# A change to a kernel

A Trainium2 kernel in raw Bass. Each change is traced through the code before it is run; then its result is given, and at the end why.

## The inputs

From the reference program:

~~~python
kernel_name = 'mk_macaron_d1_jaxref_r8_23a6ed'
~~~

The reference program's inputs, by name, type and shape:

~~~text
L0_attn_x: float32 [8, 1024, 128]
L0_attn_ln_scale: float32 [128]
L0_attn_ln_bias: float32 [128]
L0_attn_W_hidden: float32 [128, 512]
L0_attn_b_hidden: float32 [512]
L0_attn_W_qk: float32 [128, 128]
L0_attn_b_qk: float32 [128]
L0_attn_os_weight: float32 [2, 128]
L0_attn_os_bias: float32 [2, 128]
L0_attn_W_out: float32 [256, 128]
L0_attn_b_out: float32 [128]
L0_ffn_gate_w: float32 [8, 128]
L0_ffn_gate_b: float32 [8]
L0_ffn_w1: float32 [8, 128, 176]
L0_ffn_b1: float32 [8, 176]
L0_ffn_w3: float32 [8, 128, 176]
L0_ffn_b3: float32 [8, 176]
L0_ffn_w2: float32 [8, 176, 128]
L0_ffn_b2: float32 [8, 128]
L0_ffn_sw1: float32 [128, 176]
L0_ffn_sb1: float32 [176]
L0_ffn_sw3: float32 [128, 176]
L0_ffn_sb3: float32 [176]
L0_ffn_sw2: float32 [176, 128]
L0_ffn_sb2: float32 [128]
~~~

## The kernel

This version passes the check below. Parts that the changes do not touch are left out, as marked.

~~~python
from contextlib import ExitStack
import numpy as np
import concourse.bass as bass
from concourse import mybir
F32 = mybir.dt.float32
F32R = mybir.dt.float32r
I32 = mybir.dt.int32
ALU = mybir.AluOpType
ACT = mybir.ActivationFunctionType
AX = mybir.AxisListType
B, N, D = 8, 1024, 128
E, H, HID = 8, 176, 256
P = 128
HALF = N // 2
TT = HALF // P
NR = E * H // P
NBL = -(-(E + 1) * H // P)
HW = NBL * P
KT = N // P
# ... lines 20 to 26 stand in the diff
C_LNS, C_LNB, C_BQK, C_BG = C_SB2 + 1, C_SB2 + 2, C_SB2 + 3, C_SB2 + 4
# ... lines 28 to 31 left out
class Count:
    def __init__(self, first, step=0, turn=None):
        self.first, self.step, self.turn = first, step, turn
    def __add__(self, k):
        return Count(self.first + k, self.step, self.turn)
    def __sub__(self, k):
        return self + -k
    def __mul__(self, k):
        return Count(self.first * k, self.step * k, self.turn)
    def mod(self, m):
        assert self.step % m == 0
        return self.first % m
def reach(eng, sem, count):
    if count.turn is None:
        if count.first > 0:
            eng.wait_ge(sem, count.first)
    else:
        assert count.first > 0
        eng.wait_ge(sem, count.turn * count.step + count.first)
class Chunk:
# ... lines 52 to 83 stand in the diff
        def sb(name, shape, dt=F32):
            return ctx.enter_context(nc.sbuf_tensor(name, shape, dt))
        def sem(name):
            return ctx.enter_context(nc.semaphore(name))
        ring = [ctx.enter_context(nc.psum_tensor(f"ring{k}", [P, HALF], F32)) for k in range(4)]
        rwb = ctx.enter_context(nc.psum_tensor("rwb", [P, HALF], F32))
        y = ctx.enter_context(nc.psum_tensor("y", [P, HALF], F32))
        tn = ctx.enter_context(nc.psum_tensor("tn", [P, HALF], F32))
        tp = ctx.enter_context(nc.psum_tensor("tp", [P, HALF], F32))
# ... lines 93 to 98 left out
        sel_sb = sb("sel_sb", [2 * E, E * H], F32R)
# ... lines 100 to 107 left out
        ident, before = const[:, 0:P], const[:, P:P + E * E]
# ... lines 109 to 116 stand in the diff
        mx, sm, rc = sb("mx", [P, TT]), sb("sm", [P, TT]), sb("rc", [P, TT])
        lg, ex, sc, bi = (sb(k, [P, TT, E]) for k in ("lg", "ex", "sc", "bi"))
        diff = sb("diff", [P, TT, E * E])
        gt, eq = sb("gt", [P, TT, E * E]), sb("eq", [P, TT, E * E])
# ... lines 121 to 123 left out
        rwt = [sb(f"rwt{k}", [3 * E, HALF], F32R) for k in range(2)]
# ... lines 125 to 130 left out
        axf = sb("axf", [P, HALF])
        ax_h, ax_l = sb("ax_h", [P, N], F32R), sb("ax_l", [P, N], F32R)
        scratch = sb("scratch", [P, 5 * N])
        qkf, kqt = scratch[:, 0:N], scratch[:, N:2 * N]
        vf, gate = scratch[:, 2 * N:3 * N], scratch[:, 3 * N:5 * N]
# ... lines 136 to 138 left out
        o_f, o_h, o_l = sb("o_f", [P, N]), sb("o_h", [P, N], F32R), sb("o_l", [P, N], F32R)
        w_loaded = [sem(f"w_loaded{k}") for k in range(9)]
        x_loaded = sem("x_loaded")
        stored = [sem(f"stored{k}") for k in range(2)]
# ... lines 143 to 153 stand in the diff
        ys_done, yt_done, x1_done = sem("ys_done"), sem("yt_done"), sem("x1_done")
        axf_done, axh_done, axl_done = sem("axf_done"), sem("axh_done"), sem("axl_done")
        item_done, item_read = sem("item_done"), sem("item_read")
        kqf_done, kq_hi, kq_lo = sem("kqf_done"), sem("kq_hi"), sem("kq_lo")
        vh_done, vl_done = sem("vh_done"), sem("vl_done")
        a_done, ah_done, al_done, av_done = sem("a_done"), sem("ah_done"), sem("al_done"), sem("av_done")
        og_read, oh_done, o_split = sem("og_read"), sem("oh_done"), sem("o_split")
        z_done, zs_done, zt_done, x2_done = sem("z_done"), sem("zs_done"), sem("zt_done"), sem("x2_done")
        def c(k):
            return col[:, k:k + 1]
        def half(t, h):
            return t[:, h * HALF:(h + 1) * HALF]
        def tile(t, k):
            return t[:, k * P:(k + 1) * P]
# ... lines 168 to 170 left out
        acc = [y, tp]
# ... lines 172 to 174 left out
        def _(sp):
# ... lines 176 to 208 left out
            for h in range(2):
                sp.wait_ge(x1_done, 4 * B - 1 + h)
                sp.dma_start(half(out_dram[B - 1], h), half(res, h)).then_inc(stored[h], 16)
            sp.wait_ge(x_loaded, 16 * (B + 1))
            for h in range(2):
                sp.wait_ge(stored[h], 16 * (B + 1))
        @block.tensor
        def _(pe):
            mm = nc.tensor.matmul
            def product(out, a_h, a_l, b_h, b_l, start=True, stop=True):
# ... lines 219 to 227 stand in the diff
                for k in range(TT):
                    last = nc.tensor.transpose(tile(tn, k), tile(xn, k), ident)
                last.then_inc(xt_done, 1)
            def logits(n):
                reach(pe, xl_done, n.r + 1)
                xh, xl = xt_h[n.r.mod(2)], xt_l[n.r.mod(2)]
                for k in range(TT):
                    last = product(tn[:, k * E:(k + 1) * E], tile(xh, k), tile(xl, k),
                                   ws_h[:, O_GW:O_GW + E], ws_l[:, O_GW:O_GW + E])
                last.then_inc(lg_done, 1)
            def turn_route(n):
                reach(pe, route_step, n.r * ROUTE_STEPS + ROUTE_STEPS)
                for k in range(TT):
                    last = nc.tensor.transpose(tile(tn, k), rw3[:, k, :], ident)
                last.then_inc(rt_done, 1)
# ... lines 243 to 256 left out
            def scores(b, m):
                h, j = divmod(m, KT)
                item = SIM0 + m
                if m in (0, KT // 2, KT):
                    reach(pe, kq_lo, b * 4 + {0: 2, KT // 2: 3, KT: 4}[m])
                reach(pe, item_read, b * RING + item - 3)
                product(ring[item % 4][:], tile(k_h, j), tile(k_l, j), half(q_h, h), half(q_l, h))\
                    .then_inc(item_done, 1)
            def values(b, m):
# ... lines 266 to 275 stand in the diff
                last.then_inc(av_done, 1)
            def project(b, h):
                reach(pe, o_split, b * 2 + h + 1)
                for k in range(2):
                    w = slice(O_OUT + k * D, O_OUT + (k + 1) * D)
                    last = product(zbank[h][:], ws_h[:, w], ws_l[:, w], half(o_h, k), half(o_l, k),
                                   start=(k == 0), stop=(k == 1))
                last.then_inc(z_done, 1)
            def turn_z(b, h):
                reach(pe, zs_done, b * 2 + h + 1)
# ... lines 286 to 292 stand in the diff
                for j in range(NBL):
                    n = ch.q * NBL + j
                    if j < 2 and before == "att":
                        reach(pe, item_read, att_b * RING + RING)
                    elif j < 2 and before is None:
                        pass
                    else:
                        reach(pe, g_done, n - 1)
# ... lines 301 to 319 stand in the diff
                    elif pending and before == "att":
# ... lines 321 to 337 stand in the diff
                turn_y(ch)
            def attention(b, last_chunk, pending, prep):
                q = last_chunk.q
# ... lines 341 to 373 left out
                for m in range(2 * KT):
# ... lines 375 to 379 left out
                    if m == 5:
# ... lines 381 to 392 stand in the diff
                project(b, 1)
# ... lines 394 to 413 stand in the diff
                act_fn(ex[:], lg[:], ACT.Exp).then_inc(e_done, 1)
            def copy_route(n):
                reach(act, rt_done, n.r + 1)
                reach(act, w2_done, n.q * NBL)
                act_fn(rwt[n.r.mod(2)][:], tn[0:3 * E, :], ACT.Copy).then_inc(rt_copied, 1)
            def up(ch, j, before):
                n = ch.q * NBL + j
                reach(act, w3_done, n + 1)
                if j < 2 and before == "att":
                    reach(act, a_done, ch.att_b * (2 * KT) + 2 * KT)
                else:
                    reach(act, g_done, n - 1)
                act_fn(u[n.mod(2)][:], ring[2 * n.mod(2)][:], ACT.Identity, bias=c(C_B3 + j))\
                    .then_inc(u_done, 1)
# ... lines 428 to 435 left out
            def high(ch, j, before=None):
                n = ch.q * NBL + j
                if j < NR:
                    reach(act, p_done, ch.q * NR + j + 1)
                else:
                    reach(act, s_done, n + 1)
                if j < 4 and before == "att":
                    reach(act, av_done, ch.att_b * (2 * KT) + 2 * KT)
                else:
                    reach(act, w2_done, n - 3)
                act_fn(p_h[n.mod(4)][:], p[n.mod(2)][:], ACT.Copy).then_inc(hi_done, 1)
            def half_y(ch):
# ... lines 448 to 478 stand in the diff
                reach(act, z_done, b * 2 + h + 1)
# ... lines 480 to 484 left out
            def item(b, k):
                reach(act, item_done, b * RING + k + 1)
                bank = ring[k % 4]
                if k < 2:
                    reach(act, kqf_done, b * 4)
                    act_fn(half(qkf, k), bank[:], ACT.Silu, bias=c(C_BQK)).then_inc(item_read, 1)
                elif k < 2 + TT:
                    reach(act, vl_done, b * TT + k - 2 - 1)
# ... lines 493 to 499 stand in the diff
                reach(act, item_done, b * RING + SIM0 + m + 1)
                if m < 2:
                    reach(act, g_done, after_ffn(b))
                else:
                    reach(act, a_done, b * (2 * KT) + m - 1)
                act_fn(u[m % 2][:], ring[(SIM0 + m) % 4][:], ACT.Relu, scale=1.0 / N).then_inc(item_read, 1)
# ... lines 506 to 516 stand in the diff
                if pending:
                    half_y(last_chunk)
                for k in range(3 + TT, SIM0):
                    item(b, k)
                for m in range(2 * KT):
# ... lines 522 to 533 stand in the diff
                    act.wait_ge(w_loaded[k], 16)
                    act_fn(dst, src, ACT.Copy).then_inc(copies_done, 1)
# ... lines 536 to 543 stand in the diff
        def _(dve):
            v = nc.vector
            def sources(n):
                return {"xin": xin, "xa": xa, "xb": xb}[n.source]
# ... lines 548 to 553 stand in the diff
                        reach(dve, x_loaded, (n.b + 1) * 16)
                    if n.source == "xa":
# ... lines 556 to 604 stand in the diff
                at = n.r * ROUTE_STEPS
                if part == 0:
                    l3 = tn[:, 0:TT * E].rearrange("p (t e) -> p t e", e=E)
                    reach(dve, route_step, at)
                    reach(dve, lg_done, n.r + 1)
                    v.tensor_reduce(mx[:], l3, AX.X, ALU.max).then_inc(route_step, 1)
                    reach(dve, route_step, at + 1)
                    v.tensor_tensor(lg[:], l3, wide(mx), ALU.subtract).then_inc(route_step, 1)
                elif part == 1:
                    reach(dve, e_done, n.r + 1)
                    v.tensor_reduce(sm[:], ex[:], AX.X, ALU.add).then_inc(route_step, 1)
                    reach(dve, route_step, at + 3)
                    v.reciprocal(rc[:], sm[:]).then_inc(route_step, 1)
                elif part == 2:
                    reach(dve, route_step, at + 4)
                    v.tensor_tensor(sc[:], ex[:], wide(rc), ALU.mult).then_inc(route_step, 1)
                    reach(dve, route_step, at + 5)
# ... lines 622 to 636 stand in the diff
                    last.then_inc(route_step, 1)
                    v.tensor_tensor(rw3[:, :, E:2 * E], rw[:], rwh[:].bitcast(F32), ALU.subtract)\
                        .then_inc(route_step, 1)
            def product(ch, j, before):
                n = ch.q * NBL + j
                reach(dve, w1_done, n + 1)
                reach(dve, u_done, n + 1)
                if j < 4 and before == "att":
                    reach(dve, al_done, ch.att_b * (2 * KT) + 2 * KT)
                else:
                    reach(dve, s_done, n - 3)
                    done = ch.q * NR + max(j - 3, 0)
                    reach(dve, p_done, done)
                v.scalar_tensor_tensor(g[n.mod(4)][:], ring[2 * n.mod(2) + 1][:], c(C_B1 + j), u[n.mod(2)][:],
                                       ALU.add, ALU.mult).then_inc(g_done, 1)
# ... lines 652 to 657 left out
            def residual(ch):
                reach(dve, yt_done, ch.q + 1)
                src, dst = (xin, xa) if ch.ffn == 1 else (xb, res)
                if ch.ffn == 2:
                    reach(dve, stored[ch.half], ch.b * 16 + 16)
                else:
                    reach(dve, x2_done, ch.b * 2 + ch.half - 1)
                v.tensor_tensor(half(dst, ch.half), half(src, ch.half), tp[:], ALU.add).then_inc(x1_done, 1)
            def gate_o(b, h):
                reach(dve, av_done, b * (2 * KT) + (h + 1) * KT)
# ... lines 668 to 679 stand in the diff
                    reach(dve, oh_done, b * 2 + h + 1)
                    v.tensor_tensor(o_l[:], o_f[:], o_h[:].bitcast(F32), ALU.subtract).then_inc(o_split, 1)
            def residual_z(b, h):
# ... lines 683 to 722 stand in the diff
                w, bb = (C_KW, C_KB) if k % 2 == 0 else (C_QW, C_QB)
                v.tensor_scalar(half(kqt, k % 2), half(qkf, k // 2), c(w), c(bb), ALU.mult, ALU.add)\
                    .then_inc(kqf_done, 1)
                reach(dve, kqf_done, b * 4 + k + 1)
                v.tensor_copy(half((k_h, q_h)[k % 2], k // 2), half(kqt, k % 2)).then_inc(kq_hi, 1)
# ... lines 728 to 743 left out
            def attention(b, last_chunk, pending, prep):
# ... lines 745 to 754 left out
                for m in range(2 * KT):
# ... lines 756 to 758 left out
                    if m == 5:
                        norm(prep, 5)
                    if m == 5:
# ... lines 762 to 780 stand in the diff
                split_o(b, 1, 1)
                residual_z(b, 1)
            def prepare(n):
# ... lines 784 to 795 stand in the diff
                v.memset(rw3[:], 0.0).then_inc(split_done, 1)
# ... lines 797 to 814 left out
            link_chunks_and_run(dve, ffn, residual, attention, attention_rest,
                                prepare=prepare, prepare_att=prepare_att, start=start)
        @block.gpsimd
        def _(pool):
            gp = nc.gpsimd
            def low(ch, j):
                n = ch.q * NBL + j
# ... lines 822 to 860 stand in the diff
                hi, lo = ((k_h, k_l), (q_h, q_l))[k % 2]
                gp.tensor_tensor(half(lo, k // 2), half(kqt, k % 2), half(hi, k // 2).bitcast(F32),
                                 ALU.subtract).then_inc(kq_lo, 1)
# ... lines 864 to 868 left out
            def low_a(b, m):
                reach(pool, ah_done, b * (2 * KT) + m + 1)
# ... lines 871 to 878 stand in the diff
                low_kq(b, 1)
# ... lines 880 to 884 left out
# ... lines 885 to 894 stand in the diff
# ... lines 895 to 897 left out
def link_chunks_and_run(eng, ffn, ffn_rest, attention, attention_rest, prepare, prepare_att, start):
    def follow(n, before_kind, before):
        n.before_kind, n.before = before_kind, before
        return n
    start()
    c, first, second, att, following = phases_before()
# ... lines 904 to 934 stand in the diff
        attention(b, c[3], True, following)
    c, first, second = phases_after()
    c[0].att_b = Count(B - 1)
    c[1].before = c[0]
    follow(first, "ffn", Count(4 * B - 1))
# ... lines 940 to 948 stand in the diff
# ... lines 949 to 971 left out
    before = np.tril(np.ones((E, E), np.float32), -1).reshape(1, E * E)
# ... lines 973 to 989 left out
~~~

## The check

Each version is built for the chip and then run in the instruction-level simulator with its race detector on. The run must end, and the outputs must be finite and agree with the reference within bounds. A version can fail by a data race, a semaphore race, a deadlock, NaN or inf, wrong values, a read of memory that it has not written, or a refusal by the build. The simulator fills memory that was never written with NaN and refuses most reads of bytes that still belong to an earlier tile. The race detector takes semaphore waits and drains, with what follows from them, as order. Queue order serves between TensorE's matmuls and transposes, except in the row-tile case below; on another engine it does not order a compute instruction's write after an earlier compute instruction's read, whatever the distance. It also counts as data races, when nothing orders them, two engines on one PSUM bank and 32-partition quadrant, reads included; two matmuls from different row tiles of one tiling mode into one bank and quadrant; and two Pool instructions in which different Q7 cores both read or both write the same 16 partitions, the cores being counted from each operand's start partition. A wait on an engine's compute instruction covers its earlier compute instructions. Most reads of SBUF or PSUM bytes last written under another tensor's name are refused, padding included.

## Change 1, to the kernel above

~~~diff
--- before.py
+++ after.py
@@ -20,7 +20,7 @@
 RING = 2 + TT + 4 + 2 * KT
 SIM0 = RING - 2 * KT
 LAG = 3
-NORM_STEPS, ROUTE_STEPS, RANK_STEPS = 14, 11, 5
+NORM_STEPS, ROUTE_STEPS = 14, 14
 EPS = 1e-5
 C_B1, C_B3 = 0, NBL
 C_SB2 = 2 * NBL
@@ -52,32 +52,33 @@
     def __init__(self, q, r, b, half, ffn):
         self.q, self.r, self.b, self.half, self.ffn = q, r, b, half, ffn
 class Norm:
-    def __init__(self, u, kind, source, b, half, r=None, q=None):
-        self.u, self.kind, self.source, self.b, self.half, self.r, self.q = u, kind, source, b, half, r, q
+    def __init__(self, u, i, kind, source, b, half, r=None, q=None):
+        self.u, self.i, self.kind, self.source, self.b, self.half, self.r, self.q = u, i, kind, source, b, half, r, q
+        self.halves = (half,) if kind == "ffn" else (0, 1)
 def phases_before():
     c = [Chunk(Count(k), Count(k), Count(0), k, 1) for k in range(2)]
-    first = Norm(Count(0), "ffn", "xin", Count(0), 0, Count(0), Count(-1))
-    second = Norm(Count(1), "ffn", "xin", Count(0), 1, Count(1), Count(0))
-    att = [Norm(Count(2 + h), "att", "xa", Count(0), h) for h in range(2)]
-    following = Norm(Count(4), "ffn", "xin", Count(1), 0, Count(2), Count(1))
+    first = Norm(Count(0), Count(0), "ffn", "xin", Count(0), 0, Count(0), Count(-1))
+    second = Norm(Count(1), Count(1), "ffn", "xin", Count(0), 1, Count(1), Count(0))
+    att = Norm(Count(2), Count(2), "att", "xa", Count(0), 0)
+    following = Norm(Count(3), Count(4), "ffn", "xin", Count(1), 0, Count(2), Count(1))
     return c, first, second, att, following
 def phases_of_turn(turn):
-    q, u = Count(2, 4, turn), Count(5, 6, turn)
+    q, u, i = Count(2, 4, turn), Count(4, 5, turn), Count(5, 6, turn)
     b, last = Count(1, 1, turn), Count(0, 1, turn)
     c = [Chunk(q + k, q + k, b if k < 2 else last, k % 2, 1 if k < 2 else 2) for k in range(4)]
     preps = [
-        [Norm(u, "ffn", "xin", b, 1, q + 1, q)],
-        [Norm(u + 1, "ffn", "xb", last, 0, q + 2, q + 1)],
-        [Norm(u + 2, "ffn", "xb", last, 1, q + 3, q + 2)],
-        [Norm(u + 3, "att", "xa", b, 0), Norm(u + 4, "att", "xa", b, 1)],
+        Norm(u, i, "ffn", "xin", b, 1, q + 1, q),
+        Norm(u + 1, i + 1, "ffn", "xb", last, 0, q + 2, q + 1),
+        Norm(u + 2, i + 2, "ffn", "xb", last, 1, q + 3, q + 2),
+        Norm(u + 3, i + 3, "att", "xa", b, 0),
     ]
-    following = Norm(u + 5, "ffn", "xin", b + 1, 0, q + 4, q + 3)
+    following = Norm(u + 4, i + 5, "ffn", "xin", b + 1, 0, q + 4, q + 3)
     return c, preps, b, following
 def phases_after():
-    q, u, b = 4 * B - 2, 6 * B - 1, Count(B - 1)
+    q, u, i, b = 4 * B - 2, 5 * B - 1, 6 * B - 1, Count(B - 1)
     c = [Chunk(Count(q + k), Count(q + 1 + k), b, k, 2) for k in range(2)]
-    first = Norm(Count(u), "ffn", "xb", b, 0, Count(q + 1), Count(q))
-    second = Norm(Count(u + 1), "ffn", "xb", b, 1, Count(q + 2), Count(q))
+    first = Norm(Count(u), Count(i), "ffn", "xb", b, 0, Count(q + 1), Count(q))
+    second = Norm(Count(u + 1), Count(i + 1), "ffn", "xb", b, 1, Count(q + 2), Count(q))
     return c, first, second
 def build(nc, x, cols, consts, sel, w1, w3, w2, wsmall, b2, bv, out):
     with ExitStack() as ctx:
@@ -109,8 +110,8 @@
         ones_f = const[0:2, P + E * E:]
         xin, xa, xb = sb("xin", [P, KT * D]), sb("xa", [P, KT * D]), sb("xb", [P, KT * D])
         res = sb("res", [P, KT * D])
-        st, mv = sb("st", [P, TT, 6]), sb("mv", [P, TT, 2])
-        vv, ri, t1, t2 = sb("vv", [P, TT]), sb("ri", [P, TT], I32), sb("t1", [P, TT]), sb("t2", [P, TT])
+        st, mv = sb("st", [P, KT, 6]), sb("mv", [P, KT, 2])
+        vv, ri, t1, t2 = sb("vv", [P, KT]), sb("ri", [P, KT], I32), sb("t1", [P, KT]), sb("t2", [P, KT])
         xn = sb("xn", [P, HALF])
         xt_h = [sb(f"xt_h{k}", [P, HALF], F32R) for k in range(2)]
         xt_l = [sb(f"xt_l{k}", [P, HALF], F32R) for k in range(2)]
@@ -143,11 +144,11 @@
         moved = sem("moved")
         copies_done = sem("copies_done")
         split_done = sem("split_done")
-        passed_dve, passed_pool = sem("passed_dve"), sem("passed_pool")
+        passed_dve = sem("passed_dve")
         norm_step, xn_ready, xt_done = sem("norm_step"), sem("xn_ready"), sem("xt_done")
         xh_done, xl_done = sem("xh_done"), sem("xl_done")
         lg_done, route_step, e_done = sem("lg_done"), sem("route_step"), sem("e_done")
-        rank_step, rt_done, rt_copied = sem("rank_step"), sem("rt_done"), sem("rt_copied")
+        rt_done, rt_copied = sem("rt_done"), sem("rt_copied")
         w3_done, w1_done, rwb_done, w2_done = sem("w3_done"), sem("w1_done"), sem("rwb_done"), sem("w2_done")
         u_done, g_done, s_done, p_done = sem("u_done"), sem("g_done"), sem("s_done"), sem("p_done")
         hi_done, lo_done = sem("hi_done"), sem("lo_done")
@@ -219,9 +220,11 @@
                 mm(out, a_h, b_h, start=start, stop=False)
                 mm(out, a_l, b_h, start=False, stop=False)
                 return mm(out, a_h, b_l, start=False, stop=stop)
-            def turn_x(n):
-                reach(pe, xn_ready, n.u + 1)
-                if n.before_kind == "ffn":
+            def turn_x(n, h=0):
+                reach(pe, xn_ready, n.i + h + 1)
+                if h == 1:
+                    reach(pe, axf_done, n.b * 2 + 1)
+                elif n.before_kind == "ffn":
                     reach(pe, rt_copied, n.before)
                 elif n.before_kind == "att":
                     reach(pe, axf_done, n.before)
@@ -266,10 +269,10 @@
                 h, j = divmod(m, KT)
                 if h == 0 and j % 2 == 0:
                     reach(pe, vl_done, b * TT + j // 2 + 1)
-                if m == KT:
-                    reach(pe, og_read, b * 2 + 1)
                 reach(pe, al_done, b * (2 * KT) + m + 1)
                 for k in range(2):
+                    if m == KT:
+                        reach(pe, og_read, b * 4 + k + 1)
                     cut = slice(j * HID + k * P, j * HID + (k + 1) * P)
                     last = product(acc[k][:], v_h[:, cut], v_l[:, cut], p_h[m % 4][:], p_l[m % 4][:],
                                    start=(j == 0), stop=(j == KT - 1))
@@ -286,7 +289,7 @@
                 for k in range(TT):
                     last = nc.tensor.transpose(tile(zbank[h], k), tile(ys, k), ident)
                 last.then_inc(zt_done, 1)
-            def ffn(ch, before, pending, preps):
+            def ffn(ch, before, pending, prep):
                 xh, xl = xt_h[ch.r.mod(2)], xt_l[ch.r.mod(2)]
                 att_b = None if before != "att" else ch.att_b
                 reach(pe, xl_done, ch.r + 1)
@@ -301,19 +304,13 @@
                     pair = 2 * n.mod(2)
                     product(ring[pair][:], tile(w3_h, j), tile(w3_l, j), xh[:], xl[:]).then_inc(w3_done, 1)
                     product(ring[pair + 1][:], tile(w1_h, j), tile(w1_l, j), xh[:], xl[:]).then_inc(w1_done, 1)
-                    if 1 <= j <= NR:
-                        if j == 1:
-                            reach(pe, rt_copied, ch.r + 1)
-                        if j == 1 and before == "att":
-                            reach(pe, x2_done, att_b * 2 + 1)
-                        reach(pe, p_done, ch.q * NR + j - 1)
-                        mm(rwb[:], tile(sel_sb, j - 1), rwt[ch.r.mod(2)][0:2 * E, :],
-                           start=True, stop=True).then_inc(rwb_done, 1)
+                    if j == 0:
+                        turn_route(ch.norm)
                     if j >= LAG:
                         if j == LAG and before == "ffn":
                             reach(pe, ys_done, ch.q)
                         if j == LAG and before == "att":
-                            reach(pe, og_read, att_b * 2 + 2)
+                            reach(pe, og_read, att_b * 4 + 3)
                         down(ch, j - LAG)
                     elif pending and before == "ffn":
                         down(ch.before, NBL - LAG + j)
@@ -321,17 +318,24 @@
                         values(att_b, 2 * KT - LAG + j)
                     if pending and before == "ffn" and j == 3:
                         turn_y(ch.before)
-                    if pending and before == "att" and j == 4:
+                    if pending and before == "att" and j == 6:
                         project(att_b, 1)
-                    if pending and before == "att" and j == 5:
+                    if pending and before == "att" and j == 7:
                         turn_z(att_b, 1)
-                    for k, nm in enumerate(preps):
-                        if j == (4, 10)[k]:
-                            turn_x(nm)
-                        if nm.kind == "ffn" and j == 6:
-                            logits(nm)
-                        if nm.kind == "ffn" and j == 11:
-                            turn_route(nm)
+                    if prep and j == 5:
+                        turn_x(prep)
+                    if prep and prep.kind == "att" and j == 7:
+                        turn_x(prep, 1)
+                    if prep and prep.kind == "ffn" and j == 7:
+                        logits(prep)
+                    if j < NR:
+                        if j == 0:
+                            reach(pe, rt_copied, ch.r + 1)
+                        if j == 0 and before == "att":
+                            reach(pe, x2_done, att_b * 2 + 1)
+                        reach(pe, p_done, ch.q * NR + j)
+                        mm(rwb[:], tile(sel_sb, j), rwt[ch.r.mod(2)][0:2 * E, :],
+                           start=True, stop=True).then_inc(rwb_done, 1)
             def ffn_rest(ch):
                 for j in range(NBL - LAG, NBL):
                     down(ch, j)
@@ -381,12 +385,10 @@
                         turn_x(prep)
                     if m == 8:
                         logits(prep)
-                    if m == 12:
+                    if m == 13:
                         project(b, 0)
-                    if m == 13:
+                    if m == 14:
                         turn_z(b, 0)
-                    if m == 14:
-                        turn_route(prep)
             def attention_rest(b):
                 for m in range(2 * KT - LAG, 2 * KT):
                     values(b, m)
@@ -394,20 +396,20 @@
                 turn_z(b, 1)
             link_chunks_and_run(
                 pe, ffn, ffn_rest, attention, attention_rest,
-                prepare=lambda n: (turn_x(n), logits(n), turn_route(n)),
-                prepare_att=turn_x,
+                prepare=lambda n: (turn_x(n), logits(n)),
+                prepare_att=lambda n: (turn_x(n), turn_x(n, 1)),
                 start=lambda: (pe.wait_ge(w_loaded[0], 16), pe.wait_ge(split_done, SPLITS), pe.wait_ge(moved, 32)),
             )
         @block.scalar
         def _(act):
             act_fn = nc.scalar.activation
-            def copy_x(n):
-                reach(act, xt_done, n.u + 1)
+            def copy_x(n, h=0):
+                reach(act, xt_done, n.i + h + 1)
                 if n.kind == "ffn":
                     reach(act, w1_done, n.q * NBL)
                     act_fn(xt_h[n.r.mod(2)][:], tn[:], ACT.Copy).then_inc(xh_done, 1)
                 else:
-                    reach(act, axl_done, n.b * 2 + n.half)
+                    reach(act, axl_done, n.b * 2 + h)
                     act_fn(axf[:], tn[:], ACT.Identity, bias=c(C_LNB), scale=c(C_LNS)).then_inc(axf_done, 1)
             def exp(n):
                 reach(act, route_step, n.r * ROUTE_STEPS + 2)
@@ -448,31 +450,31 @@
                 reach(act, w2_done, ch.q * NBL + NBL)
                 reach(act, yt_done, ch.q)
                 act_fn(ys[:], y[:], ACT.Identity, bias=hb2[:, 0:1], scale=0.5).then_inc(ys_done, 1)
-            def ffn(ch, before, pending, preps):
+            def ffn(ch, before, pending, prep):
                 for j in range(NBL):
-                    up(ch, j, before)
+                    if pending and before == "ffn" and j == 3:
+                        half_y(ch.before)
                     if j >= 1:
                         silu(ch, j - 1)
                     elif pending and before == "ffn":
                         silu(ch.before, NBL - 1)
-                    if j >= 2:
-                        high(ch, j - 2, before)
+                    up(ch, j, before)
+                    if j >= 1:
+                        high(ch, j - 1, before)
                     elif pending and before == "ffn":
-                        high(ch.before, NBL - 2 + j)
-                    if pending and before == "ffn" and j == 2:
-                        half_y(ch.before)
-                    if pending and before == "att" and j == 5:
+                        high(ch.before, NBL - 1)
+                    if j == 0:
+                        copy_route(ch.norm)
+                    if pending and before == "att" and j == 7:
                         bias_z(ch.att_b, 1)
-                    for k, nm in enumerate(preps):
-                        if j == (5, 11)[k]:
-                            copy_x(nm)
-                        if nm.kind == "ffn" and j == 8:
-                            exp(nm)
-                        if nm.kind == "ffn" and j == NBL - 1:
-                            copy_route(nm)
+                    if prep and j == 6:
+                        copy_x(prep)
+                    if prep and prep.kind == "att" and j == 8:
+                        copy_x(prep, 1)
+                    if prep and prep.kind == "ffn" and j == 9:
+                        exp(prep)
             def ffn_rest(ch):
                 silu(ch, NBL - 1)
-                high(ch, NBL - 2)
                 high(ch, NBL - 1)
                 half_y(ch)
             def bias_z(b, h):
@@ -493,7 +495,7 @@
                     act_fn(half(vf, k % 2), bank[:], ACT.Silu).then_inc(item_read, 1)
                 else:
                     kk = k - 2 - TT
-                    reach(act, og_read, b * 2)
+                    reach(act, og_read, b * 4)
                     act_fn(gate[:, kk * HALF:(kk + 1) * HALF], bank[:], ACT.Silu,
                            bias=c(C_BG + kk // 2)).then_inc(item_read, 1)
             def relu(b, m):
@@ -506,11 +508,10 @@
             def attention(b, last_chunk, pending, prep):
                 if pending:
                     silu(last_chunk, NBL - 1)
-                    high(last_chunk, NBL - 2)
                 item(b, 0)
-                item(b, 1)
                 if pending:
                     high(last_chunk, NBL - 1)
+                item(b, 1)
                 for k in range(2, 2 + TT):
                     item(b, k)
                 item(b, 2 + TT)
@@ -522,12 +523,10 @@
                     relu(b, m)
                     if m == 6:
                         copy_x(prep)
-                    if m == 10:
+                    if m == 9:
                         exp(prep)
-                    if m == 13:
+                    if m == 14:
                         bias_z(b, 0)
-                    if m == 2 * KT - 1:
-                        copy_route(prep)
             def start():
                 for dst, src, k in ((ws_h[:], xb[:, 0:WS], 2), (w3_h[:], stage[1], 3), (w1_h[:], stage[0], 4),
                                     (w2_h[:], stage[2], 5)):
@@ -536,8 +535,8 @@
                 act.wait_ge(split_done, SPLITS)
             link_chunks_and_run(
                 act, ffn, ffn_rest, attention, lambda b: bias_z(b, 1),
-                prepare=lambda n: (copy_x(n), exp(n), copy_route(n)),
-                prepare_att=copy_x,
+                prepare=lambda n: (copy_x(n), exp(n)),
+                prepare_att=lambda n: (copy_x(n), copy_x(n, 1)),
                 start=start,
             )
         @block.vector
@@ -548,6 +547,9 @@
             def norm(n, part):
                 at = n.u * NORM_STEPS
                 src = sources(n)
+                tiles = TT * len(n.halves)
+                if n.kind == "ffn":
+                    src = half(src, n.half)
                 if part == 0:
                     reach(dve, norm_step, at)
                     if n.source == "xin" and n.half == 0:
@@ -556,49 +558,51 @@
                         reach(dve, x1_done, n.q_of_source + 1)
                     if n.source == "xb":
                         reach(dve, x2_done, n.b * 2 + n.half + 1)
-                    for k in range(TT):
-                        last = v.bn_stats(st[:, k, :], tile(half(src, n.half), k))
+                    for k in range(tiles):
+                        last = v.bn_stats(st[:, k, :], tile(src, k))
                     last.then_inc(norm_step, 1)
                 elif part == 1:
-                    reach(dve, xn_ready, n.u)
+                    reach(dve, xn_ready, n.i)
                     reach(dve, norm_step, at + 1)
                     dve.sem_inc(passed_dve, 1)
-                    for k in range(TT):
+                    for k in range(tiles):
                         last = v.bn_aggr(mv[:, k, :], st[:, k, :])
                     last.then_inc(norm_step, 1)
                 elif part == 2:
                     reach(dve, norm_step, at + 2)
                     one, two = (1.0, EPS) if n.kind == "ffn" else (1.0 + EPS, EPS * EPS)
-                    v.tensor_scalar(vv[:], mv[:, :, 1], one, two, ALU.mult, ALU.add).then_inc(norm_step, 1)
+                    v.tensor_scalar(vv[:, 0:tiles], mv[:, 0:tiles, 1], one, two, ALU.mult, ALU.add).then_inc(norm_step, 1)
                     reach(dve, norm_step, at + 3)
-                    v.tensor_scalar(ri[:], vv[:].bitcast(I32), 1, None, ALU.logical_shift_right)\
+                    v.tensor_scalar(ri[:, 0:tiles], vv[:, 0:tiles].bitcast(I32), 1, None, ALU.logical_shift_right)\
                         .then_inc(norm_step, 1)
                     reach(dve, norm_step, at + 4)
-                    v.tensor_scalar(ri[:], ri[:], -1.0, float(0x5F3759DF), ALU.mult, ALU.add)\
+                    v.tensor_scalar(ri[:, 0:tiles], ri[:, 0:tiles], -1.0, float(0x5F3759DF), ALU.mult, ALU.add)\
                         .then_inc(norm_step, 1)
                 elif part <= 5:
                     k = at + 5 + 3 * (part - 3)
-                    r = ri[:].bitcast(F32)
+                    r, t1_, t2_ = ri[:, 0:tiles].bitcast(F32), t1[:, 0:tiles], t2[:, 0:tiles]
                     reach(dve, norm_step, k)
-                    v.scalar_tensor_tensor(t1[:], r, -0.5, r, ALU.mult, ALU.mult).then_inc(norm_step, 1)
+                    v.scalar_tensor_tensor(t1_, r, -0.5, r, ALU.mult, ALU.mult).then_inc(norm_step, 1)
                     reach(dve, norm_step, k + 1)
-                    v.tensor_tensor(t2[:], t1[:], vv[:], ALU.mult).then_inc(norm_step, 1)
+                    v.tensor_tensor(t2_, t1_, vv[:, 0:tiles], ALU.mult).then_inc(norm_step, 1)
                     reach(dve, norm_step, k + 2)
-                    v.scalar_tensor_tensor(r, t2[:], 1.5, r, ALU.add, ALU.mult).then_inc(norm_step, 1)
-                else:
+                    v.scalar_tensor_tensor(r, t2_, 1.5, r, ALU.add, ALU.mult).then_inc(norm_step, 1)
+                else:
+                    h = part - 6
                     reach(dve, norm_step, at + NORM_STEPS)
-                    reach(dve, xt_done, n.u)
+                    reach(dve, xt_done, n.i + h)
                     for k in range(TT):
-                        last = v.tensor_scalar(tile(xn, k), tile(half(src, n.half), k), mv[:, k, 0:1],
-                                               ri[:, k:k + 1].bitcast(F32), ALU.subtract, ALU.mult)
+                        t = h * TT + k
+                        last = v.tensor_scalar(tile(xn, k), tile(src, t), mv[:, t, 0:1],
+                                               ri[:, t:t + 1].bitcast(F32), ALU.subtract, ALU.mult)
                     last.then_inc(xn_ready, 1)
             def low_x(n):
                 reach(dve, xh_done, n.r + 1)
                 k = n.r.mod(2)
                 v.tensor_tensor(xt_l[k][:], tn[:], xt_h[k][:].bitcast(F32), ALU.subtract).then_inc(xl_done, 1)
-            def high_ax(n):
-                reach(dve, axf_done, n.b * 2 + n.half + 1)
-                v.tensor_copy(half(ax_h, n.half), axf[:]).then_inc(axh_done, 1)
+            def high_ax(n, h):
+                reach(dve, axf_done, n.b * 2 + h + 1)
+                v.tensor_copy(half(ax_h, h), axf[:]).then_inc(axh_done, 1)
             def wide(t):
                 return t[:].unsqueeze(2).to_broadcast([P, TT, E])
             def route(n, part):
@@ -622,15 +626,28 @@
                     gb = col[:, C_GB:C_GB + E].unsqueeze(1).to_broadcast([P, TT, E])
                     v.tensor_tensor(bi[:], sc[:], gb, ALU.add).then_inc(route_step, 1)
                 elif part == 3:
-                    reach(dve, rank_step, n.r * RANK_STEPS + RANK_STEPS)
+                    mine = bi[:].unsqueeze(3).to_broadcast([P, TT, E, E])
+                    other = bi[:].unsqueeze(2).to_broadcast([P, TT, E, E])
+                    first = before.unsqueeze(1).to_broadcast([P, TT, E * E])
+                    reach(dve, route_step, at + 6)
+                    v.tensor_tensor(diff[:].rearrange("p t (e f) -> p t e f", f=E), other, mine, ALU.subtract)\
+                        .then_inc(route_step, 1)
+                    reach(dve, route_step, at + 7)
+                    v.scalar_tensor_tensor(eq[:], diff[:], 0.0, first, ALU.is_equal, ALU.mult)\
+                        .then_inc(route_step, 1)
+                elif part == 4:
+                    reach(dve, route_step, at + 8)
+                    v.scalar_tensor_tensor(gt[:], diff[:], 0.0, eq[:], ALU.is_gt, ALU.add).then_inc(route_step, 1)
+                    reach(dve, route_step, at + 9)
                     v.tensor_reduce(rank[:], gt[:].rearrange("p t (e f) -> p t e f", f=E), AX.X, ALU.add)\
                         .then_inc(route_step, 1)
-                    reach(dve, route_step, at + 7)
+                elif part == 5:
+                    reach(dve, route_step, at + 10)
                     v.scalar_tensor_tensor(rw[:], rank[:], 2.0, sc[:], ALU.is_lt, ALU.mult).then_inc(route_step, 1)
-                    reach(dve, route_step, at + 8)
+                    reach(dve, route_step, at + 11)
                     v.tensor_copy(rwh[:], rw[:]).then_inc(route_step, 1)
                 else:
-                    reach(dve, route_step, at + 9)
+                    reach(dve, route_step, at + 12)
                     reach(dve, rt_done, n.r)
                     for k in (0, 2):
                         last = v.tensor_copy(rw3[:, :, k * E:(k + 1) * E], rwh[:].bitcast(F32))
@@ -668,12 +685,11 @@
                 reach(dve, item_read, b * RING + SIM0)
                 reach(dve, o_split, b * 2 + h)
                 for k in range(2):
-                    last = v.tensor_tensor(half(o_f, k), acc[k][:],
-                                           gate[:, (2 * k + h) * HALF:(2 * k + h + 1) * HALF], ALU.mult)
-                last.then_inc(og_read, 1)
+                    v.tensor_tensor(half(o_f, k), acc[k][:], gate[:, (2 * k + h) * HALF:(2 * k + h + 1) * HALF],
+                                    ALU.mult).then_inc(og_read, 1)
             def split_o(b, h, part):
                 if part == 0:
-                    reach(dve, og_read, b * 2 + h + 1)
+                    reach(dve, og_read, b * 4 + 2 * h + 2)
                     reach(dve, z_done, b * 2 + h)
                     v.tensor_copy(o_h[:], o_f[:]).then_inc(oh_done, 1)
                 else:
@@ -683,40 +699,47 @@
                 reach(dve, zt_done, b * 2 + h + 1)
                 reach(dve, x1_done, b * 4 + h + 1)
                 v.tensor_tensor(half(xb, h), half(xa, h), zbank[h][:], ALU.add).then_inc(x2_done, 1)
-            def ffn(ch, before, pending, preps):
+            def ffn(ch, before, pending, prep):
                 for j in range(NBL):
-                    product(ch, j, before)
-                    slot(ch, 2 * j, before, pending, preps)
                     if 1 <= j <= NR:
                         weigh(ch, j - 1)
-                    slot(ch, 2 * j + 1, before, pending, preps)
-            def slot(ch, s, before, pending, preps):
-                if pending and before == "ffn" and s == 8:
-                    residual(ch.before)
-                if pending and before == "att":
-                    if s == 5:
-                        gate_o(ch.att_b, 1)
-                    if s == 6:
-                        split_o(ch.att_b, 1, 0)
-                    if s == 7:
-                        split_o(ch.att_b, 1, 1)
-                    if s == 12:
-                        residual_z(ch.att_b, 1)
-                for k, nm in enumerate(preps):
-                    first = (0, 13)[k]
-                    if first <= s < first + 7:
-                        norm(nm, s - first)
-                    if nm.kind == "att" and s == first + 10:
-                        high_ax(nm)
-                    if nm.kind == "ffn":
-                        if s == 11:
-                            low_x(nm)
-                        if s == 14:
-                            route(nm, 0)
-                        if s in (17, 18):
-                            route(nm, s - 16)
-                        if s in (21, 22):
-                            route(nm, s - 18)
+                    product(ch, j, before)
+                    if pending and before == "ffn" and j == 5:
+                        residual(ch.before)
+                    if pending and before == "att":
+                        if j == 2:
+                            gate_o(ch.att_b, 1)
+                        if j in (4, 5):
+                            split_o(ch.att_b, 1, j - 4)
+                        if j == 9:
+                            residual_z(ch.att_b, 1)
+                    if prep:
+                        if j == 0:
+                            norm(prep, 0)
+                            norm(prep, 1)
+                        if 1 <= j <= 4:
+                            norm(prep, j + 1)
+                        if j == 4:
+                            norm(prep, 6)
+                        if prep.kind == "att":
+                            if j == 6:
+                                norm(prep, 7)
+                            if j in (7, 9):
+                                high_ax(prep, (j - 7) // 2)
+                        else:
+                            if j == 7:
+                                low_x(prep)
+                            if j == 8:
+                                route(prep, 0)
+                            if j == 10:
+                                route(prep, 1)
+                                route(prep, 2)
+                            if j == 11:
+                                route(prep, 3)
+                                route(prep, 4)
+                            if j == 12:
+                                route(prep, 5)
+                                route(prep, 6)
             def kq(b, k):
                 reach(dve, item_read, b * RING + k // 2 + 1)
                 reach(dve, kq_lo, b * 4 + k - 1)
@@ -762,19 +785,22 @@
                         norm(prep, 6)
                     if m == 7:
                         low_x(prep)
-                    if m == 9:
+                    if m == 8:
                         route(prep, 0)
                     if m == 10:
                         gate_o(b, 0)
-                    if m == 11:
-                        split_o(b, 0, 0)
-                        split_o(b, 0, 1)
-                    if m in (12, 13):
-                        route(prep, m - 11)
+                    if m in (11, 12):
+                        split_o(b, 0, m - 11)
+                    if m == 13:
+                        route(prep, 1)
+                        route(prep, 2)
                     if m == 14:
-                        residual_z(b, 0)
                         route(prep, 3)
                         route(prep, 4)
+                    if m == 15:
+                        route(prep, 5)
+                        residual_z(b, 0)
+                        route(prep, 6)
             def attention_rest(b):
                 gate_o(b, 1)
                 split_o(b, 1, 0)
@@ -784,12 +810,14 @@
                 for k in range(7):
                     norm(n, k)
                 low_x(n)
-                for k in range(5):
+                for k in range(7):
                     route(n, k)
             def prepare_att(n):
-                for k in range(7):
+                for k in range(8):
                     norm(n, k)
-                high_ax(n)
+                    if k == 6:
+                        high_ax(n, 0)
+                high_ax(n, 1)
             def start():
                 dve.wait_ge(w_loaded[1], 16)
                 v.tensor_scalar(hb2[:], c(C_SB2), 0.5, None, ALU.mult).then_inc(split_done, 1)
@@ -822,39 +850,19 @@
                 reach(pool, hi_done, n + 1)
                 gp.tensor_tensor(p_l[n.mod(4)][:], p[n.mod(2)][:], p_h[n.mod(4)][:].bitcast(F32),
                                  ALU.subtract).then_inc(lo_done, 1)
-            def rank_experts(n):
-                at = n.r * RANK_STEPS
-                mine = bi[:].unsqueeze(3).to_broadcast([P, TT, E, E])
-                other = bi[:].unsqueeze(2).to_broadcast([P, TT, E, E])
-                d4 = diff[:].rearrange("p t (e f) -> p t e f", f=E)
-                reach(pool, route_step, n.r * ROUTE_STEPS + 6)
-                gp.tensor_tensor(d4, other, mine, ALU.subtract).then_inc(rank_step, 1)
-                reach(pool, rank_step, at + 1)
-                pool.sem_inc(passed_pool, 1)
-                gp.tensor_scalar(gt[:], diff[:], 0.0, None, ALU.is_gt).then_inc(rank_step, 1)
-                gp.tensor_scalar(eq[:], diff[:], 0.0, None, ALU.is_equal).then_inc(rank_step, 1)
-                reach(pool, rank_step, at + 3)
-                gp.tensor_tensor(eq[:], eq[:], before.unsqueeze(1).to_broadcast([P, TT, E * E]), ALU.mult)\
-                    .then_inc(rank_step, 1)
-                reach(pool, rank_step, at + 4)
-                gp.tensor_tensor(gt[:], gt[:], eq[:], ALU.add).then_inc(rank_step, 1)
-            def low_ax(n):
-                reach(pool, axh_done, n.b * 2 + n.half + 1)
-                gp.tensor_tensor(half(ax_l, n.half), axf[:], half(ax_h, n.half).bitcast(F32), ALU.subtract)\
+            def low_ax(n, h):
+                reach(pool, axh_done, n.b * 2 + h + 1)
+                gp.tensor_tensor(half(ax_l, h), axf[:], half(ax_h, h).bitcast(F32), ALU.subtract)\
                     .then_inc(axl_done, 1)
-            def ffn(ch, before, pending, preps):
+            def ffn(ch, before, pending, prep):
                 for j in range(NBL):
-                    if j >= 2:
-                        low(ch, j - 2)
+                    if j >= 1:
+                        low(ch, j - 1)
                     elif pending and before == "ffn":
-                        low(ch.before, NBL - 2 + j)
-                    for k, nm in enumerate(preps):
-                        if nm.kind == "ffn" and j == 9:
-                            rank_experts(nm)
-                        if nm.kind == "att" and j == (6, 12)[k]:
-                            low_ax(nm)
+                        low(ch.before, NBL - 1)
+                    if prep and prep.kind == "att" and j in (8, 10):
+                        low_ax(prep, (j - 8) // 2)
             def ffn_rest(ch):
-                low(ch, NBL - 2)
                 low(ch, NBL - 1)
             def low_kq(b, k):
                 reach(pool, kq_hi, b * 4 + k + 1)
@@ -871,8 +879,6 @@
                 gp.tensor_tensor(p_l[m % 4][:], g[m % 4][:], p_h[m % 4][:].bitcast(F32), ALU.subtract)\
                     .then_inc(al_done, 1)
             def attention(b, last_chunk, pending, prep):
-                if pending:
-                    low(last_chunk, NBL - 2)
                 low_kq(b, 0)
                 if pending:
                     low(last_chunk, NBL - 1)
@@ -885,10 +891,8 @@
                 low_v(b, 3)
                 for m in range(2 * KT):
                     low_a(b, m)
-                    if m == 13:
-                        rank_experts(prep)
             link_chunks_and_run(pool, ffn, ffn_rest, attention, None,
-                                prepare=rank_experts, prepare_att=low_ax,
+                                prepare=lambda n: None, prepare_att=lambda n: (low_ax(n, 0), low_ax(n, 1)),
                                 start=lambda: pool.wait_ge(w_loaded[0], 16))
 SPLITS = 11
 def after_ffn(b):
@@ -904,31 +908,27 @@
     c[1].before = c[0]
     follow(first, None, None)
     follow(second, "ffn", Count(1))
-    follow(att[0], "ffn", Count(2))
-    follow(att[1], "att", Count(1))
+    follow(att, "ffn", Count(2))
     follow(following, "att", Count(2))
-    for h in range(2):
-        att[h].q_of_source = Count(h)
+    att.q_of_source = Count(1)
+    c[0].norm, c[1].norm = first, second
     prepare(first)
-    ffn(c[0], None, False, [second])
-    ffn(c[1], "ffn", True, [])
+    ffn(c[0], None, False, second)
+    ffn(c[1], "ffn", True, None)
     ffn_rest(c[1])
-    for n in att:
-        prepare_att(n)
+    prepare_att(att)
     attention(Count(0), c[1], False, following)
     with eng.Fori(0, B - 1) as turn:
         c, preps, b, following = phases_of_turn(turn)
         for k in range(1, 4):
             c[k].before = c[k - 1]
         c[0].att_b = b - 1
-        follow(preps[0][0], "ffn", c[0].r + 1)
-        follow(preps[1][0], "ffn", c[1].r + 1)
-        follow(preps[2][0], "ffn", c[2].r + 1)
-        follow(preps[3][0], "ffn", c[3].r + 1)
-        follow(preps[3][1], "att", b * 2 + 1)
+        for k in range(4):
+            follow(preps[k], "ffn", c[k].r + 1)
+            c[k].norm = preps[k - 1]
+        c[0].norm = Norm(None, None, "ffn", "xin", b, 0, c[0].r, c[0].q - 1)
         follow(following, "att", b * 2 + 2)
-        for h in range(2):
-            preps[3][h].q_of_source = c[h].q
+        preps[3].q_of_source = c[1].q
         ffn(c[0], "att", True, preps[0])
         for k in range(1, 4):
             ffn(c[k], "ffn", True, preps[k])
@@ -940,9 +940,10 @@
     follow(second, "ffn", Count(4 * B))
     if attention_rest is not None:
         attention_rest(Count(B - 1))
+    c[0].norm, c[1].norm = first, second
     prepare(first)
-    ffn(c[0], "att", False, [second])
-    ffn(c[1], "ffn", True, [])
+    ffn(c[0], "att", False, second)
+    ffn(c[1], "ffn", True, None)
     ffn_rest(c[1])
 def kernel(L0_attn_x, L0_attn_ln_scale, L0_attn_ln_bias, L0_attn_W_hidden, L0_attn_b_hidden, L0_attn_W_qk,
            L0_attn_b_qk, L0_attn_os_weight, L0_attn_os_bias, L0_attn_W_out, L0_attn_b_out, L0_ffn_gate_w,
~~~

### Trace

1. The diff in order.
   - Constants: `ROUTE_STEPS` 11 to 14; `RANK_STEPS` removed.
   - `Norm` gains `i` and `halves`; both attention halves form one norm. `u` advances 5 per turn, `i` advances 6.
   - `st`, `mv`, `vv`, `ri`, `t1`, `t2` widen from TT to KT. `rank_step` and `passed_pool` go.
   - PE: `turn_x` takes `h`. `values` waits `og_read` per bank, 4 counts per b. `turn_route` moves from the preparation into `ffn` at j == 0, and leaves `attention` and `prepare`. The rwb matmul moves to the end of trip j. Project and turn_z are shifted.
   - ACT: `high` lags 1 instead of 2; `half_y` sits at j == 3; `copy_route` moves to `ffn` j == 0 and leaves `attention` and `prepare`.
   - DVE: wider norm, rank work taken over from Pool, new slots.
   - Pool: `rank_experts` removed; `low` lags 1.
   - Driver: `c[k].norm` set; one attention norm.

2. Norm step counts. Part 0 gives 1, part 1 gives 1, part 2 gives 3, and parts 3 to 5 give 9: 14 = `NORM_STEPS`. Numbering: `u` is 0 to 3 before the loop. Turn 0 has 4 to 8 and turn 6 has 34 to 38, so the last phase starts at 5B-1 = 39. `i` is 0 to 4 before the loop (attention takes 2 and 3), turn 6 has 41 to 46, and the last phase starts at 6B-1 = 47. Both agree.

3. Norm shapes. Attention uses tiles = 8 with `st` of [P, KT, 6], and `tile(src, t)` runs to column 1024, the width of `xa`. For an FFN norm `src` is already the half, h = 0. The attention norm's part 7 waits `xt_done` of `n.i + 1`, so `xn` is free after the first transpose. That closes.

4. Route step counts. Parts 0, 1 and 2 give 6; diff 7, eq 8, gt 9, rank 10, rw 11, rwh 12, two copies 13, residue 14. The waits `at + 6` to `at + 12` match each predecessor. `gt` computes (diff > 0) + eq, and `eq` computes (diff == 0) * before, the old Pool formula. The operands are SBUF and legal on VectorE. Reuse of `diff` by the next route follows through the route_step chain.

5. Does the earlier `high` deadlock an FFN? With NBL = 13 and NR = 11, DVE trip j does `weigh(ch, j - 1)` and then `product(ch, j)`. PE issues rwb j at the end of trip j, before the next blocks. ACT issues silu j-1, up j, high j-1. High j-1 needs weigh j-1, which needs silu j-1 and rwb j-1, both earlier. `half_y(ch.before)` at j == 3 needs `down(before, 12)`, which PE issues at j = 2. `turn_y` at PE j = 3 then needs that half_y. No cycle there.

6. Bank `y` and `tp` after attention. `gate_o(b,1)` increments og_read to 4b+3 after reading y and 4b+4 after reading tp. `down(ch, 0)` waits `att_b * 4 + 3` and writes y. `values` at m = KT waits 4b+1 for y and 4b+2 for tp. `split_o` waits `b*4 + 2*h + 2`. These agree.

7. `turn_route` and `copy_route` in an ordinary turn. Chunk r calls `turn_route(ch.norm)` at j == 0, taking rt_done to r+1. Then `copy_route` takes rt_copied to r+1. The next norm's `turn_x` at j == 5 waits `c[k].r + 1`. Route part 6 of the next norm waits `rt_done` of its own r = chunk r + 1. Both hold. For `c[0].norm` the values are r = c[0].r and q = c[0].q - 1. On turn 0 that is q = 1, so w2_done reaches 13, covering chunk 0, the last reader of `rwt[0]`. That holds.

8. Does the number of routes still match the r numbering at the end? The loop is `Fori(0, B - 1)`, turns 0 to 6. On turn 6, q = 2 + 24 = 26, the chunks have r = 26 to 29, and `following` has r = q + 4 = 30 with b + 1 = 8. That norm belongs to no chunk of the kernel: `phases_after` gives its chunks `Count(q + 1 + k)` with q = 30, so r = 31 and 32. In the code before, the spare norm r = 30 was still transposed and copied in `attention` (`if m == 14: turn_route(prep)` and `copy_route(prep)` at m == 2*KT-1), so the counts reached 31.

9. The new count. `turn_route` is now called only from `ffn`, once per chunk. The calls are 2 before the loop and 4 × 7 = 28 in it, 30 in all, for r = 0 to 29. The same holds for `copy_route`. After the last turn rt_done = 30 and rt_copied = 30. The spare norm r = 30 still does its transposes, logits and all 14 route steps, but nothing turns it.

10. What waits on the missing count? `follow(first, "ffn", Count(4 * B - 1))` sets before = 31. The last phase runs `prepare(first)` before any further `ffn`. On PE, `turn_x(first)` executes `reach(pe, rt_copied, n.before)`, which is a wait for 31 with the semaphore at 30. The next `copy_route` is in ACT's `ffn(c[0])`. It needs rt_done from PE's `turn_route(c[0].norm)`, which stands behind the blocked `turn_x` on PE's queue. PE never gets there.

11. Could another increment supply it? The `rt_copied` increment is in `copy_route` alone and the `rt_done` increment in `turn_route` alone. The left-out attention lines are unchanged from a version that already did one of each per FFN norm, the spare one included, through the lines now removed, and whose waits fitted 31. On DVE, `route(first, 6)` also waits `rt_done` of 31 and could not be met either, so the stop is doubled. `attention_rest` runs earlier and adds none.

12. Other candidates before that point. rwb at j == 0 waits `x2_done, att_b * 2 + 1`, which `residual_z(b, 0)` at m == 15 supplies. Project 1 at j = 6 follows split_o at DVE j = 5. Pool's `low` at j-1 waits hi_done n+1. `axf` is overwritten only after `axl_done` of `n.b * 2 + h`. In these printed lines no unordered pair was found.

13. Weighing: the loop phases count consistently. The discarded norm r = 30 is no longer turned or copied, while the last phase still numbers from 31. PE would wait for rt_copied 31 with 30 given, on every schedule. The forecast is a hang at the last phase's preparation.

Verdict before the run: it deadlocks (chance of passing: 3 in 100).

### Result

The version deadlocked.

~~~text
DeadlockException: Deadlock detected!
simulate(): machine quiescent with 50 timeline(s) still parked — deadlock:
  core 0 I-114: parked on SemWait { wait: SyncWait { sync_type: semaphore, id: 138, ant_name: Some("x1_done"), wait_mode: sem_ge_imm, wait_value: Some(31), wait_reg: None }, receive_overhead_ns: 0 }
  core 0 I-2234: parked on SemWait { wait: SyncWait { sync_type: semaphore, id: 125, ant_name: Some("rt_copied"), wait_mode: sem_ge_imm, wait_value: Some(31), wait_reg: None }, receive_overhead_ns: 29 }
~~~

## Trying a fix

Steps 8 to 10 found this fault: I-2234, waiting for `rt_copied` 31, is PE's `turn_x(first)`, with 30 given. I-114, `x1_done` 31, is the store waiting downstream. A repair must supply route 30's turn and copy after attention; renumbering would touch several waits and slots.

~~~diff
--- before.py
+++ after.py
@@ -75,4 +75,6 @@
     following = Norm(u + 4, i + 5, "ffn", "xin", b + 1, 0, q + 4, q + 3)
     return c, preps, b, following
+def spare_norm():
+    return Norm(None, None, "ffn", "xin", Count(B), 0, Count(4 * B - 2), Count(4 * B - 3))
 def phases_after():
     q, u, i, b = 4 * B - 2, 5 * B - 1, 6 * B - 1, Count(B - 1)
@@ -396,5 +398,5 @@
                 turn_z(b, 1)
             link_chunks_and_run(
-                pe, ffn, ffn_rest, attention, attention_rest,
+                pe, ffn, ffn_rest, attention, lambda b: (attention_rest(b), turn_route(spare_norm())),
                 prepare=lambda n: (turn_x(n), logits(n)),
                 prepare_att=lambda n: (turn_x(n), turn_x(n, 1)),
@@ -535,5 +537,5 @@
                 act.wait_ge(split_done, SPLITS)
             link_chunks_and_run(
-                act, ffn, ffn_rest, attention, lambda b: bias_z(b, 1),
+                act, ffn, ffn_rest, attention, lambda b: (bias_z(b, 1), copy_route(spare_norm())),
                 prepare=lambda n: (copy_x(n), exp(n)),
                 prepare_att=lambda n: (copy_x(n), copy_x(n, 1)),
~~~

Route 30 reaches `route_step` 434 in the last attention, so `turn_route` can run and `copy_route` follows, bringing both counts to 31. `w2_done` 377 covers chunk 28, the last reader of `rwt[0]`. The first norm then waits 31 and the second 32, both supplied. `tn` is likely free there, since the left-out `zbank` seems to hold `rwb` and `tp`. The last phase has not yet run under the new order, which leaves the main risk. Chance of passing: 85 in 100.

The patched version passed the check.

The run confirms that route 30's turn and copy complete the count and that the last phase then ends; the patched version was not run on a chip. The patch cures the fault, at the price of work whose table no chunk reads. "must" and "slots" overstate: the `rt_done` and `rt_copied` waits could instead be numbered by chunk with `n.r.mod(2)` kept. The forecast guessed at the left-out `zbank`; the pass does not prove its layout.

## Why change 1 failed

A `wait_ge` above all the increments that can come before it never passes. The rule comes from the code. Before the change, `turn_route(prep)` and `copy_route(prep)` in `attention` also served the spare norm, so routes and copies kept one numbering. Moving both to the chunks split that numbering, while the waits after the loop kept the old one. A chip would hang too, since the Trainium skill's page on debugging hangs names unsatisfiable semaphore waits as a cause.

The trace in hindsight. The forecast before the change ran was right, by the real cause. Steps 8 to 10 decided it, and their counts hold. Step 11 argued partly from left-out attention lines; the deadlock bears out that no other increment came in time. Its second wait, `route(first, 6)` on `rt_done`, could not be met either, but the stop is not doubled: DVE stands earlier, at `low_x(first)`, which needs `copy_x(first)` and so the blocked `turn_x(first)`. The patched version supplies `rt_done` 31 with the same spare turn. The trace did not list the later waits for 32, in `copy_route` and before the rwb matmul, which the spare turn and copy also bring within reach.

To carry over. When an increment moves to a place that may run a different number of times, such as from the preparation of a norm to its use by a chunk, recount it, discarded preparations included, and recheck every later wait that is numbered by the old index.
